# A change to a kernel

A Trainium2 kernel in raw Bass. Each change is traced through the code before it is run; then its result is given, and at the end why.

## The inputs

From the reference program:

~~~python
kernel_name = 'mk_gnn_ffn_d2_gnn_r8_9b8248'
~~~

The reference program's inputs, by name, type and shape:

~~~text
x: float32 [6250, 256]
src: int32 [100000]
dst: int32 [100000]
edge_attr_128: float32 [100000, 128]
L0_gnn_W: float32 [256, 8, 32]
L0_gnn_att_src: float32 [8, 32]
L0_gnn_att_dst: float32 [8, 32]
L0_gnn_bias: float32 [256]
L0_ffn_gamma: float32 [256]
L0_ffn_beta: float32 [256]
L0_ffn_Wr: float32 [256, 8]
L0_ffn_br: float32 [8]
L0_ffn_W1: float32 [8, 256, 512]
L0_ffn_b1: float32 [8, 512]
L0_ffn_W2: float32 [8, 512, 256]
L0_ffn_b2: float32 [8, 256]
L1_gnn_W_edge: float32 [128, 256]
L1_gnn_b_edge: float32 [256]
L1_gnn_W1: float32 [256, 256]
L1_gnn_b1: float32 [256]
L1_gnn_W2: float32 [256, 256]
L1_gnn_b2: float32 [256]
L1_gnn_eps: float32 []
L1_gnn_gamma: float32 [256]
L1_gnn_beta: float32 [256]
L1_ffn_router_w1: float32 [256, 128]
L1_ffn_router_b1: float32 [128]
L1_ffn_router_w2: float32 [128, 6]
L1_ffn_router_b2: float32 [6]
L1_ffn_expert_w1: float32 [6, 256, 256]
L1_ffn_expert_b1: float32 [6, 256]
L1_ffn_expert_w2: float32 [6, 256, 256]
L1_ffn_expert_b2: float32 [6, 256]
L1_ffn_expert_w3: float32 [6, 256, 256]
L1_ffn_expert_b3: float32 [6, 256]
~~~

## The kernel

This version passes the check below. Parts that the changes do not touch are left out, as marked.

~~~python
import concourse.bass as bass
from concourse import mybir
from contextlib import ExitStack
fp32 = mybir.dt.float32
bf16 = mybir.dt.bfloat16
i32 = mybir.dt.int32
i16 = mybir.dt.int16
u32 = mybir.dt.uint32
ALU = mybir.AluOpType
ACT = mybir.ActivationFunctionType
AX = mybir.AxisListType
P = 128
N = 6250
D = 256
KD = D // P
E = 100000
HEADS = 8
HD = D // HEADS
# ... lines 19 to 22 left out
NT = -(-N // P)
FULL_T = N // P
TAIL = N - FULL_T * P
CB = 8
EB = CB * P
NB = -(-E // EB)
NCH = NB * CB
# ... lines 30 to 35 left out
HC = CB // 2
BQ = P // CB
# ... lines 38 to 46 left out
NA = NT + 1
XW = D + 2
REGION = NT * P + GN
HW = HD + 1
MSG = HEADS * HW
SC = 2 * CB
NS = NCH // SC
SLOTS = 4
# ... lines 55 to 59 left out
def new_semaphore(nc, mem, ctx, name):
    s = ctx.enter_context(nc.semaphore(name))
    mem.used.append(s)
    return s
def gather_semaphore(nc, mem, name):
    return mem.top.enter_context(nc.semaphore(name))
# ... lines 66 to 71 left out
    mem.used = []
def body_pairs(eng, mem, body):
    at = slice(body, body + 1) if isinstance(body, int) else bass.ds(body, 1)
# ... lines 75 to 78 left out
    before = eng.snap(further + body)
    return first, count, before, further
def two_pairs(nc, eng, mem, body):
    at = slice(body, body + 2) if isinstance(body, int) else bass.ds(body, 2)
# ... lines 83 to 90 left out
def phase_front(nc, mem, a):
    WN = MSG + HEADS
    XB, HB_ = 2, 2
    with ExitStack() as ctx:
        sb = lambda n, s, d=fp32: ctx.enter_context(nc.sbuf_tensor(f"fr_{n}", s, d))
        pb = lambda n, s: ctx.enter_context(nc.psum_tensor(f"fr_{n}", s, fp32))
        sem = lambda n: new_semaphore(nc, mem, ctx, f"fr_{n}")
        room = mem.acc[:, :, :].rearrange("p t f -> p (t f)")
# ... lines 99 to 123 left out
        Wh = lambda k: W[:, k, 0:MSG].rearrange("p (h w) -> p h w", w=HW)
# ... lines 125 to 135 left out
        made, zeroed, x_tail_in = sem("made"), sem("zeroed"), sem("x_tail_in")
# ... lines 137 to 148 left out
        block = ctx.enter_context(nc.Block(no_gpsimd_drain=True))
# ... lines 150 to 155 left out
        def _(pool):
            pool.memset(mem.ident[:, :], 1.0).then_inc(made, 1)
            pool.wait_ge(made, 1)
            pool.affine_select(out=mem.ident[:, :], in_=mem.ident[:, :], compare_op=ALU.is_equal, fill=0.0,
                               base=0, pattern=[[-1, P]], channel_multiplier=1).then_inc(made, 1)
            pool.memset(mem.perm[:, :, :], 1.0).then_inc(made, 1)
            pool.wait_ge(made, 3)
            for w, (base, sign) in enumerate(((1, -1), (-P, 1))):
                pool.affine_select(out=mem.perm[:, w, 0:P].rearrange("p (h c) -> p h c", c=SC),
                                   in_=mem.perm[:, w, 0:P].rearrange("p (h c) -> p h c", c=SC),
                                   compare_op=ALU.is_equal, fill=0.0, base=base, pattern=[[sign * SC, HEADS], [sign, SC]],
                                   channel_multiplier=1).then_inc(made, 1)
                pool.affine_select(out=mem.perm[:, w, P:VW], in_=mem.perm[:, w, P:VW],
                                   compare_op=ALU.is_equal, fill=0.0, base=-(SC - 1) * (1 - w), pattern=[[-SC, HEADS]],
                                   channel_multiplier=1).then_inc(made, 1)
            pool.wait_ge(made, 7)
            pool.memset(mem.perm[:, :, 0:P].rearrange("p w (h c) -> p w h c", c=SC)[:, :, :, 0], 0.0).then_inc(made, 1)
            pool.iota(mem.iota_row[:, :], pattern=[[1, P]], base=0, channel_multiplier=0,
                      allow_small_or_imprecise_dtypes=True).then_inc(made, 1)
            pool.iota(mem.node_id[:, :], pattern=[[P, NT]], base=0, channel_multiplier=1,
                      allow_small_or_imprecise_dtypes=True).then_inc(made, 1)
            pool.iota(mem.neg_base[:, :], pattern=[[-P, NT]], base=0, channel_multiplier=0,
                      allow_small_or_imprecise_dtypes=True).then_inc(made, 1)
            pool.wait_ge(made, 11)
        @block.sync
        def _(sp):
# ... lines 182 to 187 left out
            def store(n):
                s = n % HB_
                sp.wait_ge(h_taken, (n + 1) * RT)
                sp.dma_start(mem.h_table[n * RT * P:(n + 1) * RT * P, :].rearrange("(t p) f -> p t f", p=P),
                             hs[:, s, :, 0:MSG]).then_inc(h_stored[s], 16)
            store(0)
            sp.wait_ge(step, 6)
            sp.dma_start(mem.reset_flat[0:1].unsqueeze(0), first_reset[:, :]).then_inc(stored, 16)
# ... lines 196 to 210 left out
            sp.dma_start(flat[:, :, :], mem.range_flat[:, :].unsqueeze(0)).then_inc(back, 16)
# ... lines 212 to 219 left out
            sp.dma_start(mem.flags[:, :, :].rearrange("o k w -> o (k w)"),
                         mem.flags_flat[:, :].rearrange("k w -> (k w)").unsqueeze(0)).then_inc(flags_in, 16)
# ... lines 222 to 225 left out
        def _(dve):
# ... lines 227 to 253 left out
            def take(n):
# ... lines 255 to 257 left out
                v.tensor_copy(mem.a_node[:, tiles, 0:HEADS],
                              hs[:, s, :, 0:MSG].rearrange("p t (h w) -> p t h w", w=HW)[:, :, :, HD])
                v.tensor_copy(mem.a_node[:, tiles, HEADS:2 * HEADS], hs[:, s, :, MSG:WN]).then_inc(a_taken, 1)
# ... lines 261 to 270 left out
            for k in range(KD):
                for w in range(2):
                    v.tensor_tensor(prod[:, k, w, :].rearrange("p (h d) -> p h d", d=HD), Wh(k)[:, :, 0:HD],
                                    att[:, w, :].rearrange("p (h d) -> p h d", d=HD), ALU.mult).then_inc(prods, 1)
            norms(0)
            dve.wait_ge(prods, 2 * KD)
            for k in range(KD):
                for w, of in enumerate((Wh(k)[:, :, HD], W[:, k, MSG:WN])):
                    v.tensor_reduce(of, prod[:, k, w, :].rearrange("p (h d) -> p h d", d=HD), AX.X, ALU.add).then_inc(w_ready, 1)
# ... lines 280 to 315 left out
            for w, op in ((0, ALU.min), (1, ALU.max)):
                ins = v.tensor_reduce(mm[:, w, :], ps_m[0:CQ, w, :].rearrange("q (b c) -> q b c", c=CB), AX.X, op)
# ... lines 318 to 331 left out
            for h in range(2):
                at = slice(h * HEADS // 2, (h + 1) * HEADS // 2)
                v.tensor_copy(chain_rows[:, 0, at, 1:SC], any_end[:, 0, 0:SC - 1].unsqueeze(1)
                              .to_broadcast([NS, HEADS // 2, SC - 1])).then_inc(ends_step, 1)
                v.tensor_copy(chain_rows[:, 1, at, 1:SC], any_end[:, 1, SC - 1:0:-1].unsqueeze(1)
                              .to_broadcast([NS, HEADS // 2, SC - 1])).then_inc(ends_step, 1)
# ... lines 338 to 350 left out
            dve.wait_ge(made, 11)
            p_col = mem.node_id[:, 0:1]
            batches = lambda t: t[:, :].rearrange("p (b c) -> p b c", c=CB)
# ... lines 354 to 359 left out
            v.tensor_tensor(batches(rel_i), batches(mem.dst_e), base_f[:, 0:NB].unsqueeze(2).to_broadcast([P, NB, CB]),
# ... lines 361 to 367 left out
            v.tensor_scalar(mem.in_next[:, :], past_f[:, 0:NB], p_col, None, ALU.is_gt).then_inc(windowed, 1)
            v.tensor_scalar(mem.in_first[:, :], past_f[:, 0:NB], p_col, None, ALU.is_le).then_inc(windowed, 1)
# ... lines 370 to 397 left out
        def _(pe):
            pe.wait_ge(made, 2)
# ... lines 400 to 446 left out
        def _(act):
            for k in range(KD):
                act.dma_start(Wh(k)[:, :, 0:HD], a["L0_gnn_W"][k * P:(k + 1) * P, :, :]).then_inc(w_in, 16)
# ... lines 450 to 452 left out
            for raw, e in ((raw_src, a["src"]), (raw_dst, a["dst"])):
# ... lines 454 to 456 left out
                act.dma_start(raw[edge_rows:edge_rows + 1, CQ - 1, 0:E % P],
                              e[whole + edge_rows * P:E].unsqueeze(0)).then_inc(loaded, 16)
            act.dma_start(raw_next[:, 0:CQ - 1, :],
                          a["dst"][1:whole + 1].rearrange("(q p e) -> p q e", p=P, e=P)).then_inc(loaded, 16)
            act.dma_start(raw_next[0:edge_rows, CQ - 1, :],
                          a["dst"][whole + 1:whole + 1 + edge_rows * P].rearrange("(p e) -> p e", e=P)).then_inc(loaded, 16)
            act.dma_start(raw_next[edge_rows:edge_rows + 1, CQ - 1, 0:E % P - 1],
                          a["dst"][whole + 1 + edge_rows * P:E].unsqueeze(0)).then_inc(loaded, 16)
# ... lines 465 to 505 left out
def tile_at(tensor, t, w=None):
    if isinstance(t, int):
        return tensor[:, t, :] if w is None else tensor[:, t, 0:w]
    ap = tensor[:, bass.ds(t, 1), :] if w is None else tensor[:, bass.ds(t, 1), 0:w]
    return ap.rearrange("p a f -> p (a f)")
def col(tensor, t):
    return tensor[:, t:t + 1] if isinstance(t, int) else tensor[:, bass.ds(t, 1)]
# ... lines 513 to 520 left out
def cols(tensor, at, n):
    return tensor[:, at:at + n] if isinstance(at, int) else tensor[:, bass.ds(at, n)]
def chunks(tensor, at, n):
    return tensor[:, at:at + n, :] if isinstance(at, int) else tensor[:, bass.ds(at, n), :]
def last_plus(n, b):
    return not isinstance(b, int) or b + n < NB
def gather_rows(pool, mem, msg, landed, k, j):
    c, s = k * SC + j, k % SLOTS
    pool.indirect_dma_start(msg[:, s, j, :], None, mem.h_table[:, :],
                            bass.IndirectOffsetOnAxis(ap=mem.src_idx[:, c:c + 1].bitcast(u32), axis=0)).then_inc(landed[s], 16)
def phase_node_scores(nc, mem, msg, landed):
    with ExitStack() as ctx:
        sb = lambda n, s, d=fp32: ctx.enter_context(nc.sbuf_tensor(f"ns_{n}", s, d))
        sem = lambda n: new_semaphore(nc, mem, ctx, f"ns_{n}")
        both = sb("both", [P, NT, 2 * HEADS])
# ... lines 536 to 545 left out
        ps = ctx.enter_context(nc.psum_tensor("ns_ps", [P, 2 * 512], fp32))
        ps_e = ctx.enter_context(nc.psum_tensor("ns_pse", [P, 512], fp32))
        ps_n = ctx.enter_context(nc.psum_tensor("ns_psn", [P, 512], fp32))
# ... lines 549 to 552 left out
        block = ctx.enter_context(nc.Block(no_gpsimd_drain=True))
# ... lines 554 to 561 left out
        def _(pool):
            for j in range(AHEAD):
                gather_rows(pool, mem, msg, landed, 0, j)
        @block.scalar
        def _(act):
            for t in range(0, NA, RT):
                n = min(RT, NA - t)
                nc.scalar.activation(mem.acc[:, t:t + n, :].rearrange("p t f -> p (t f)"),
                                     mem.zeros[:, 0:1].to_broadcast([P, n * MSG]), ACT.Copy).then_inc(cleared, 1)
            act.wait_ge(cleared, NR + 1)
        @block.vector
        def _(dve):
# ... lines 574 to 576 left out
            def body(b):
                for j in range(CB):
                    c = b * CB + j
                    nc.vector.tensor_copy(ends[:, 0, :], cols(mem.src_idx, c, 1).to_broadcast([P, P])).then_inc(ends_ready, 1)
                    nc.vector.tensor_copy(ends[:, 1, :], cols(mem.dst_e, c, 1).to_broadcast([P, P])).then_inc(ends_ready, 1)
# ... lines 582 to 584 left out
                    with dve.Fori(0, NT) as t:
                        q = c * NT + t
                        dve.wait_ge(ends_taken, 2 * c + 2)
                        nc.vector.tensor_scalar(inside[:, :], end_rows[:, 0, :], col(mem.node_id, t), None,
# ... lines 589 to 592 left out
                    nc.vector.tensor_copy(spread[:, :, :], a_src[:, :].unsqueeze(2).to_broadcast([P, HEADS, P]))\
# ... lines 594 to 596 left out
                    with dve.Fori(0, NT) as t:
                        q = c * NT + t
                        dve.wait_ge(taken, c + 1)
                        nc.vector.tensor_scalar(inside[:, :], end_rows[:, 1, :], col(mem.node_id, t), None,
# ... lines 601 to 604 left out
                        nc.vector.tensor_tensor(cand[:, :, :], rows[:, :, :],
                                                outside[:, :].unsqueeze(1).to_broadcast([P, HEADS, P]), ALU.add).then_inc(step, 1)
# ... lines 607 to 609 left out
                        nc.vector.tensor_tensor(tile_at(best_src, t), tile_at(best_src, t), best[:, :], ALU.max).then_inc(step, 1)
# ... lines 611 to 619 left out
            for k in range(PARTS):
                part = mem.parts[:, 0:NT, k * 2 * HEADS:(k + 1) * 2 * HEADS]
                nc.vector.tensor_copy(part, left).then_inc(split, 1)
                dve.wait_ge(split, 2 * k + 4)
                if k < PARTS - 1:
                    nc.vector.tensor_tensor(rest[:, k, :, :], left, part, ALU.subtract).then_inc(split, 1)
# ... lines 626 to 628 left out
        def _(pe):
            def body(b):
                for j in range(CB):
                    c = b * CB + j
# ... lines 633 to 636 left out
                    with pe.Fori(0, NT) as t:
                        pe.wait_ge(inside_ready, c * NT + t + 1)
                        nc.tensor.matmul(ps_n[:, 0:HEADS], inside[:, :], tile_at(mem.a_node, t)[:, 0:HEADS],
# ... lines 640 to 645 left out
def phase_attention(nc, mem, acc, msg, landed):
    LEAD = 3
    with ExitStack() as ctx:
        sb = lambda n, s, d=fp32: ctx.enter_context(nc.sbuf_tensor(f"at_{n}", s, d))
        sem = lambda n: new_semaphore(nc, mem, ctx, f"at_{n}")
        member = [sb(f"member{k}", [P, CB, P]) for k in range(3)]
# ... lines 652 to 657 left out
        resets = sb("resets", [P, 2, 2, P])
        chain_reset = sb("chain_reset", [1, 2, 2 * P])
        of_dst = sb("of_dst", [P, 2, SC, 2 * HEADS])
        score, shift, above = sb("score", [P, HEADS, SC]), sb("shift", [P, HEADS, SC]), sb("above", [P, HEADS, SC])
        run_f, run_b, run_to, run_max = (sb(n, [P, P]) for n in ("run_f", "run_b", "run_to", "run_max"))
        carry_row, carry_col = sb("carry_row", [1, 2, HEADS, SC]), sb("carry_col", [P, 2])
        bound = sb("bound", [1, 2, HEADS])
        early, fall, scale, scale_1 = (sb(n, [1, HEADS]) for n in ("early", "fall", "scale", "scale_1"))
        ps_a = ctx.enter_context(nc.psum_tensor("at_ps", [P, 3, 512], fp32))
        ps_s = ctx.enter_context(nc.psum_tensor("at_pss", [P, 2, 512], fp32))
# ... lines 668 to 673 stand in the diff
        first_cut, more_cut = sem("first_cut"), sem("more_cut")
# ... lines 675 to 680 stand in the diff
        slot_read = sem("slot_read")
        reset_in = [sem(f"reset_in{s}") for s in range(2)]
        chain_in = [sem(f"chain_in{s}") for s in range(2)]
        dst_in = [sem(f"dst_in{s}") for s in range(2)]
        CHAINED = 6
        turn = ps_t[:, 0:P]
        turn_back = ps_t[:, P:2 * P]
        cross = [ps_c[0:1, w * VW:w * VW + P] for w in range(2)]
        edge_of = [ps_c[0:1, w * VW + P:(w + 1) * VW] for w in range(2)]
# ... lines 690 to 695 stand in the diff
            rounds = (NS - LEAD - 1) // SLOTS
            with eng.Fori(0, rounds) as i:
                for s in range(SLOTS):
                    do(SLOTS * i + s, s, i)
            for k in range(rounds * SLOTS, NS):
# ... lines 701 to 703 left out
        def has(n, k):
            return not isinstance(k, int) or k + n < NS
# ... lines 706 to 708 left out
        def _(sp):
            for k in range(NS):
# ... lines 711 to 723 left out
                sp.dma_start(chain_reset[:, k % 2, :], mem.chain_flat[k, :].unsqueeze(0)).then_inc(chain_in[k % 2], 16)
        @block.gpsimd
        def _(pool):
            for k in range(NS):
                if k >= SLOTS:
                    pool.wait_ge(slot_read, k - SLOTS + 1)
                for j in range(AHEAD if k == 0 else 0, SC):
                    gather_rows(pool, mem, msg, landed, k, j)
        @block.vector
        def _(dve):
            dve.sem_inc(more_spread, 1)
            dve.sem_inc(first_summed, 2)
            dve.sem_inc(first_out, 2)
# ... lines 737 to 745 stand in the diff
            def mark_t(k, p):
                dve.wait_ge(dst_in[p], 16 * k + 16)
                if not isinstance(k, int) or k > 0:
                    dve.wait_ge(first_spread, 2 * k + (p - 1))
                nc.vector.tensor_scalar(first_t[:, p, :], dst_row[:, p, :], col(mem.node_of, 2 * k + p), None,
                                        ALU.is_equal).then_inc(first_marked, 1)
            def mark_more_t(k, p, pair):
                _, count, further = pair
                with dve.If(count > 1):
                    with dve.Fori(1, count) as r:
                        dve.wait_ge(more_spread, further + r)
                        nc.vector.tensor_scalar(more_t[:, :], dst_row[:, p, :], col(mem.neg_base, r), col(mem.node_of, 2 * k + p),
                                                ALU.add, ALU.is_equal).then_inc(more_marked, 1)
            def take_spread(k, s):
                for p in range(2):
                    ins = nc.vector.tensor_reduce(of_dst[:, s % 2, p * CB:(p + 1) * CB, :],
                                                  ps_s[:, p, 0:CB * PT].rearrange("p (c k h) -> p c h k", c=CB, k=PARTS),
                                                  AX.X, ALU.add)
                ins.then_inc(taken, 1)
            def scores(k, s, i):
                dve.wait_ge(landed[s], 16 * SC * (i + 1))
                dve.wait_ge(taken, k + 1)
                if not isinstance(k, int) or k > 0:
# ... lines 769 to 787 left out
            def flag(k, w):
                return mem.flags[0:1, k, w:w + 1] if isinstance(k, int) else \
# ... lines 790 to 800 left out
            def scan_edges(k, s, i):
                dve.wait_ge(carry_in, k + 1)
                nc.vector.tensor_tensor_scan(run_to[:, :], resets[:, s % 2, 0, :], turn, carry_col[:, 0:1],
                                             ALU.add, ALU.max).then_inc(scanned, 1)
                dve.wait_ge(scanned, 4 * k + 3)
                nc.vector.tensor_tensor_scan(run_max[:, ::-1], resets[:, s % 2, 1, ::-1], run_to[:, ::-1], carry_col[:, 1:2],
# ... lines 807 to 812 stand in the diff
                nc.vector.tensor_tensor(shift[:, :, :], score[:, :, :], above[:, :, :], ALU.subtract).then_inc(shifted, 1)
            def scale_less_one(k):
                dve.wait_ge(scale_in, k + 1)
                nc.vector.tensor_scalar(scale_1[:, :], scale[:, :], 1.0, None, ALU.subtract).then_inc(scale_ready, 1)
            def mark_first(k, p):
                b = 2 * k + p
                dve.wait_ge(first_summed, b + 1)
                mark(member[p], b, 0).then_inc(first_ready, 1)
            def add_rows(bank, k, p, t):
                b = 2 * k + p
                nc.vector.scalar_tensor_tensor(tile_at(acc, t), ps_a[:, bank, 0:MSG], col(mem.in_first, b), tile_at(acc, t),
                                               op0=ALU.mult, op1=ALU.add)
                after = (t + 1).with_bounds(min_val=0, max_val=NA - 1)
                return nc.vector.scalar_tensor_tensor(tile_at(acc, after), ps_a[:, bank, 0:MSG], col(mem.in_next, b),
                                                      tile_at(acc, after), op0=ALU.mult, op1=ALU.add)
            def add_first(k, p, pairs):
                dve.wait_ge(first_out, 2 * k + p + 2)
                dve.wait_ge(first_summed, 2 * k + p + 3)
                if p == 0:
# ... lines 832 to 841 stand in the diff
                dve.wait_ge(first_out, 2 * k + 2)
                dve.wait_ge(more_out, further + 1)
                of_tile = tile_at(acc, first).rearrange("p (h w) -> p h w", w=HW)
                nc.vector.scalar_tensor_tensor(of_tile, ps_r[:, 0:HEADS].unsqueeze(2).to_broadcast([P, HEADS, HW]), 1.0, of_tile,
                                               op0=ALU.add, op1=ALU.mult).then_inc(rescaled, 1)
            def further_windows(k, p, pairs):
                first, count, further = pairs
                with dve.If(count > 1):
                    with dve.Fori(1, count) as r:
                        dve.wait_ge(first_out, 2 * k + 4)
                        dve.wait_ge(more_out, further + r)
                        mark(member[2], 2 * k + p, r).then_inc(more_ready, 1)
# ... lines 854 to 906 left out
                further_windows(k, 0, pairs[0])
                further_windows(k, 1, pairs[1])
                if has(LEAD, k):
                    mark_more_t(k + LEAD, 0, ahead[0])
                    mark_more_t(k + LEAD, 1, ahead[1])
# ... lines 912 to 918 stand in the diff
                    nc.tensor.matmul(ps_s[:, 0, 0:HEADS], zeros[:, :], zeros[:, 0:HEADS],
                                     start=True, stop=True, skip_group_check=True).then_inc(free, 1)
                for p in range(2):
                    pe.wait_ge(first_cut, 2 * k + (p + 1))
                    pe.wait_ge(first_marked, 2 * k + (p + 1))
                    for j in range(CB):
# ... lines 925 to 929 left out
                for p in range(2):
                    _, count, further = pairs[p]
                    with pe.If(count > 1):
                        with pe.Fori(1, count) as r:
                            pe.wait_ge(more_cut, further + r)
                            pe.wait_ge(more_marked, further + r)
                            for j in range(CB):
# ... lines 937 to 959 left out
                nc.tensor.transpose(turn_back, run_max[:, :], mem.ident[:, :]).then_inc(turned_back, 1)
            def spread_scale(k):
                pe.wait_ge(scale_ready, k + 1)
                pe.wait_ge(first_ready, 2 * k + 1)
                nc.tensor.matmul(ps_r[:, 0:HEADS], member[0][0:1, 0, :], scale_1[:, :], start=True, stop=True).then_inc(scale_spread, 1)
            def products(which, k, s, p, half):
                for j in range(half * HC, (half + 1) * HC):
                    c = p * CB + j
                    ins = nc.tensor.matmul(ps_a[:, which, 0:MSG], member[which][:, j, :], msg[:, s, c, :], start=(j == 0), stop=(j == CB - 1))
                return ins
            def first_half(k, s, p, half):
# ... lines 971 to 976 stand in the diff
                    ins.then_inc(first_summed, 1)
            def further_windows(k, s, p, pairs):
                _, count, further = pairs
                with pe.If(count > 1):
# ... lines 981 to 1014 left out
        def _(act):
            def cut(out, tile, k, p):
                b = 2 * k + p
                nc.scalar.activation(out[:, 0, :], tile_at(mem.parts, tile), ACT.Copy, scale=col(mem.in_first, b))
                return nc.scalar.activation(out[:, 1, :], tile_at(mem.parts, (tile + 1).with_bounds(min_val=0, max_val=NA - 1)),
                                            ACT.Copy, scale=col(mem.in_next, b))
            def cut_first(k, pairs):
                for p in range(2):
                    if not isinstance(k, int) or k > 0:
# ... lines 1024 to 1032 left out
            def take_carry(k):
                act.wait_ge(carried, k + 1)
                nc.scalar.activation(carry_col[:, :], ps_t[:, 2 * P:2 * P + 2], ACT.Copy).then_inc(carry_in, 1)
            def scale_of(k):
                act.wait_ge(chained, CHAINED * k + 5)
# ... lines 1038 to 1043 stand in the diff
                cut_first(k, pairs)
                cut_further(k, pairs)
            take_carry(0)
            scale_of(0)
            weights(0, 0)
# ... lines 1049 to 1063 left out
def phase_route(nc, mem, a, m, src):
    NE, BUFS = m.experts, 3
    with ExitStack() as ctx:
        sb = lambda n, s, d=fp32: ctx.enter_context(nc.sbuf_tensor(f"{m.name}r_{n}", s, d))
        pb = lambda n, s: ctx.enter_context(nc.psum_tensor(f"{m.name}r_{n}", s, fp32))
        sem = lambda n: new_semaphore(nc, mem, ctx, f"{m.name}r_{n}")
# ... lines 1070 to 1075 left out
        part = lambda n: sb(n, [P, RT, NE])
        L, L2, same, cand, at, number, region = (part(n) for n in ("L", "L2", "same", "cand", "at", "number", "region"))
        hot = [part(f"hot{w}") for w in range(2)]
        low, total, pos_f = sb("low", [P, RT]), sb("total", [P, RT]), sb("pos_f", [P, RT])
        top = [sb(f"top{w}", [P, NT]) for w in range(2)]
        diff, ex, sums = sb("diff", [P, NT]), sb("ex", [P, NT]), sb("sums", [P, NT])
        pos = sb("pos", [P, NR, 2, RT], i32)
        before = sb("before", [P, P])
# ... lines 1084 to 1093 left out
        if m.attention is not None:
            heads = m.attention[:, :, :].rearrange("p t (h w) -> p t h w", w=HW)
# ... lines 1096 to 1105 left out
        w_in, made, xs_ready, tr_done, xt_ready = sem("w_in"), sem("made"), sem("xs_ready"), sem("tr_done"), sem("xt_ready")
# ... lines 1107 to 1112 left out
        block = ctx.enter_context(nc.Block(no_gpsimd_drain=True))
# ... lines 1114 to 1126 left out
        def _(sp):
# ... lines 1128 to 1138 left out
            if m.router_hidden:
                sp.dma_start(wr1[:, :, :], a["L1_ffn_router_w1"].rearrange("(k p) h -> p k h", p=P)).then_inc(w_in, 16)
                sp.dma_start(br1[:, :], a["L1_ffn_router_b1"].unsqueeze(1), allow_slow_non_contiguous=True).then_inc(w_in, 16)
# ... lines 1142 to 1169 left out
        def _(pool):
            pool.iota(number[:, :, :], pattern=[[0, RT], [1, NE]], base=-NE, channel_multiplier=0,
                      allow_small_or_imprecise_dtypes=True).then_inc(made, 1)
            pool.iota(region[:, :, :], pattern=[[0, RT], [REGION, NE]], base=0, channel_multiplier=0,
                      allow_small_or_imprecise_dtypes=True).then_inc(made, 1)
            pool.memset(before[:, :], 1.0).then_inc(made, 1)
            pool.memset(keep[:, :, :], 1.0).then_inc(made, 1)
            pool.wait_ge(made, 4)
            pool.affine_select(out=before[:, :], in_=before[:, :], compare_op=ALU.is_ge, fill=0.0,
                               base=-1, pattern=[[1, P]], channel_multiplier=-1).then_inc(made, 1)
            pool.memset(keep[:, :, 0], 0.0).then_inc(made, 1)
            pool.memset(chosen[:, :, :], 0.0).then_inc(made, 1)
            pool.memset(pad[:, :, :], 0.0).then_inc(made, 1)
            pool.iota(pad_id[:, :], pattern=[[2, GT]], base=2 * NT * P, channel_multiplier=2 * GT,
                      allow_small_or_imprecise_dtypes=True).then_inc(made, 1)
            pool.wait_ge(made, 9)
            pool.tensor_copy(pad[:, :, D], pad_id[:, :]).then_inc(made, 1)
# ... lines 1187 to 1197 left out
        def _(dve):
# ... lines 1199 to 1204 left out
            wide = lambda of: of.unsqueeze(2).to_broadcast([P, RT, NE])
# ... lines 1206 to 1212 left out
            def denominators(tiles):
                chain(v.tensor_scalar(den[:, tiles, :], heads[:, tiles, :, HD], 1e-16, None, ALU.add))
                chain(v.reciprocal(den[:, tiles, :], den[:, tiles, :]))
            def scale(n):
                tiles = slice(n * RT, (n + 1) * RT)
                chain(v.tensor_tensor(part_x[:, :, :].rearrange("p t (h d) -> p t h d", d=HD), heads[:, tiles, :, 0:HD],
                                      den[:, tiles, :].unsqueeze(3).to_broadcast([P, RT, HEADS, HD]), ALU.mult))
                dve.sem_inc(heads_read, 1)
                dve.wait_ge(bias_in, 16)
                chain(v.tensor_tensor(part_x[:, :, :], part_x[:, :, :], bias[:, :].unsqueeze(1).to_broadcast([P, RT, D]), ALU.add))
# ... lines 1223 to 1248 left out
            def take_logits(n):
                dve.wait_ge(r_done, (n + 1) * RT)
                chain(v.tensor_tensor(L[:, :, :], ps_l[:, n % 2, 0:RT * NE].rearrange("p (t e) -> p t e", e=NE),
                                      br[:, :].unsqueeze(1).to_broadcast([P, RT, NE]), ALU.add))
# ... lines 1253 to 1285 left out
            if m.attention is not None:
# ... lines 1287 to 1296 left out
                dve.wait_ge(made, 10)
# ... lines 1298 to 1311 left out
            else:
# ... lines 1313 to 1317 left out
                dve.wait_ge(made, 10)
# ... lines 1319 to 1348 left out
            chain(v.tensor_scalar(sums[:, :], ex[:, :], 1.0, None, ALU.add))
            chain(v.reciprocal(m.w12[:, :, 0], sums[:, :]))
            chain(v.tensor_tensor(m.w12[:, :, 1], m.w12[:, :, 0], ex[:, :], ALU.mult))
        @block.tensor
        def _(pe):
# ... lines 1354 to 1403 left out
            def count(n):
                if n == 0:
                    pe.wait_ge(made, 10)
# ... lines 1407 to 1442 left out
        def _(act):
# ... lines 1444 to 1475 left out
            def soften(n):
                act.wait_ge(raised, n + 1)
                nc.scalar.activation(L[:, :, :], L[:, :, :], ACT.Exp).then_inc(softened, 1)
# ... lines 1479 to 1505 left out
            nc.scalar.activation(ex[:, :], diff[:, :], ACT.Exp).then_inc(exp_done, 1)
# ... lines 1507 to 1510 left out
        ins = nc.scalar.activation(xT[:, k, 0:w], ps_t[:, k, 0:w], ACT.Identity,
                                   bias=m.gb[:, 1, k:k + 1], scale=m.gb[:, 0, k:k + 1])
    return ins
def phase_experts(nc, mem, a, m):
    NE, LAYERS = m.experts, len(m.weights)
    HB, hiddens = m.HB, m.hiddens
    HPG = hiddens * HB
    with ExitStack() as ctx:
        sb = lambda n, s, d=fp32: ctx.enter_context(nc.sbuf_tensor(f"{m.name}e_{n}", s, d))
        pb = lambda n, s: ctx.enter_context(nc.psum_tensor(f"{m.name}e_{n}", s, fp32))
        sem = lambda n: new_semaphore(nc, mem, ctx, f"{m.name}e_{n}")
# ... lines 1522 to 1538 left out
        block = ctx.enter_context(nc.Block(no_gpsimd_drain=True))
# ... lines 1540 to 1626 left out
        def _(act):
# ... lines 1628 to 1633 left out
            def turned(g):
                act.wait_ge(tr_done, g + 1)
                feature_major(nc, m, xT, ps_t, EN).then_inc(xt_ready, 1)
                act.wait_ge(dest_ready, g if isinstance(g, int) and g > 0 else (g if not isinstance(g, int) else 1))
                of = whose[:, g & 1, :, :] if isinstance(g, int) else \
# ... lines 1639 to 1650 left out
def phase_combine(nc, mem, m, out=None):
# ... lines 1652 to 1655 left out
    with ExitStack() as ctx:
        sb = lambda n, s, d=fp32: ctx.enter_context(nc.sbuf_tensor(f"{m.name}c_{n}", s, d))
        sem = lambda n: new_semaphore(nc, mem, ctx, f"{m.name}c_{n}")
# ... lines 1659 to 1661 left out
        block = ctx.enter_context(nc.Block(no_gpsimd_drain=True))
        @block.vector
        def _(dve):
            for n, (t0, nt) in enumerate(BLOCKS):
                s = n % BUFS
                dve.wait_ge(rows_in[s], 16 * (n // BUFS + 1))
                for w in range(2):
                    for j in range(nt):
                        t = t0 + j
                        ins = nc.vector.scalar_tensor_tensor(tile_at(mem.X, t), rows[:, s, j, w, :], m.w12[:, t, w:w + 1],
                                                             tile_at(mem.X, t), op0=ALU.mult, op1=ALU.add)
# ... lines 1673 to 1699 left out
def phase_combine_norm(nc, mem, m, xn, bias_ap, table):
# ... lines 1701 to 1704 left out
    with ExitStack() as ctx:
        sb = lambda n, s: ctx.enter_context(nc.sbuf_tensor(f"cn_{n}", s, fp32))
        sem = lambda n: new_semaphore(nc, mem, ctx, f"cn_{n}")
# ... lines 1708 to 1715 left out
        block = ctx.enter_context(nc.Block(no_gpsimd_drain=True))
# ... lines 1717 to 1742 left out
        def _(dve):
# ... lines 1744 to 1776 left out
            def add_bias(n):
                dve.wait_ge(scaled, n + 1)
                v.tensor_tensor(xn[:, tiles_of(n), 0:D], xn[:, tiles_of(n), 0:D],
                                bias[:, :].unsqueeze(1).to_broadcast([P, BLOCKS[n][1], D]), ALU.add).then_inc(biased, 1)
# ... lines 1781 to 1813 left out
def sparse_moe(nc, mem, a, m, src, out=None):
    with ExitStack() as ctx:
        sb = lambda n, s, d=fp32: ctx.enter_context(nc.sbuf_tensor(f"{m.name}_{n}", s, d))
# ... lines 1817 to 1833 left out
        if out is None:
            phase_combine_norm(nc, mem, m, mem.acc, a["L1_gnn_b_edge"], mem.xn_table)
        else:
            phase_combine(nc, mem, m, out)
def phase_edge_messages(nc, mem, a, acc):
    RING = 4
    with ExitStack() as ctx:
        sb = lambda n, s, d=fp32: ctx.enter_context(nc.sbuf_tensor(f"em_{n}", s, d))
        pb = lambda n, s: ctx.enter_context(nc.psum_tensor(f"em_{n}", s, fp32))
        sem = lambda n: new_semaphore(nc, mem, ctx, f"em_{n}")
        We = sb("We", [P, D])
        msg = sb("msg", [P, RING, CB, D])
        attr = sb("attr", [P, 2, CB, ED])
        attr_t = sb("attr_t", [P, 2, EB])
        member = [sb(f"member{k}", [P, CB, P]) for k in range(3)]
        ps_t = pb("pst", [P, 2, HC * P])
        ps_e = [pb(f"pse{s}", [P, HC, D]) for s in range(2)]
        ps_a = pb("psa", [P, 2, 512])
# ... lines 1852 to 1858 left out
        block = ctx.enter_context(nc.Block(no_gpsimd_drain=True))
# ... lines 1860 to 1869 left out
        def _(sp):
            sp.dma_start(We[:, :], a["L1_gnn_W_edge"]).then_inc(w_in, 16)
            def load(b, s, i):
                sp.wait_ge(tr_done, 2 * b + 2)
                if isinstance(b, int) and b == NB - 1:
# ... lines 1875 to 1880 left out
                else:
                    rows = a["edge_attr_128"][b * EB:(b + 1) * EB, :] if isinstance(b, int) else \
# ... lines 1883 to 1886 left out
        def _(pool):
            for b in range(NB):
# ... lines 1889 to 1891 left out
                for j in range(CB):
                    c = b * CB + j
                    pool.indirect_dma_start(msg[:, s, j, :], None, mem.xn_table[:, :],
# ... lines 1895 to 1897 left out
        def _(dve):
            dve.sem_inc(acc_done, 1)
            nc.vector.memset(acc[:, :, 0:D], 0.0).then_inc(cleared, 1)
# ... lines 1901 to 1906 left out
            def mark_first(b, s):
                mark(member[s % 2], b, 0).then_inc(first_ready, 1)
            def add(b, s, i):
                dve.wait_ge(landed[s], 16 * CB * (i + 1))
# ... lines 1911 to 1915 left out
            def accumulate(q, b, t, bank):
                dve.wait_ge(acc_done, q + 1)
                dve.wait_ge(summed, q + 2)
                sums = ps_a[:, bass.ds(bank, 1), 0:D].rearrange("p a f -> p (a f)")
                after = (t + 1).with_bounds(min_val=0, max_val=NA - 1)
# ... lines 1921 to 1926 left out
            def body(b, s, i):
                first, count, before, further = body_pairs(dve, mem, b)
                with dve.If(count > 1):
                    with dve.Fori(1, count) as r:
                        dve.wait_ge(summed, before + r + is_further(r))
                        mark(member[2], b, r).then_inc(more_ready, 1)
# ... lines 1933 to 1939 left out
        def _(pe):
# ... lines 1941 to 1961 left out
            def products(bank, marks, s, b):
                for j in range(CB):
                    if bank == 0 and j % HC == 0:
                        pe.wait_ge(relu_done, 2 * b + (j // HC + 1))
# ... lines 1966 to 1975 left out
            def body(b, s, i):
# ... lines 1977 to 1983 left out
                products(0, member[s % 2], s, b).then_inc(summed, 1)
                with pe.If(count > 1):
                    with pe.Fori(1, count) as r:
                        pe.wait_ge(more_ready, further + r)
                        pe.wait_ge(acc_done, before + r + is_further(r))
                        products(1, member[2], s, b).then_inc(summed, 1)
            batches(pe, body)
        @block.scalar
        def _(act):
# ... lines 1993 to 2001 left out
            def body(b, s, i):
                for h in range(2):
                    half = slice(h * HC, (h + 1) * HC)
                    act.wait_ge(add_done, 2 * b + (h + 1))
                    nc.scalar.activation(msg[:, s, half, :], msg[:, s, half, :], ACT.Relu).then_inc(relu_done, 1)
# ... lines 2007 to 2009 left out
def hidden_of(acc, g, k, j=0, nt=None):
# ... lines 2011 to 2013 left out
def phase_node_hidden(nc, mem, a, acc, scale, shift):
    NQ = NG + 1
    with ExitStack() as ctx:
        sb = lambda n, s, d=fp32: ctx.enter_context(nc.sbuf_tensor(f"ml_{n}", s, d))
        pb = lambda n, s: ctx.enter_context(nc.psum_tensor(f"ml_{n}", s, fp32))
        sem = lambda n: new_semaphore(nc, mem, ctx, f"ml_{n}")
# ... lines 2020 to 2035 left out
        block = ctx.enter_context(nc.Block(no_gpsimd_drain=True))
# ... lines 2037 to 2046 left out
        def _(dve):
# ... lines 2048 to 2061 left out
            def see(g):
                dve.wait_ge(h2_ready, g + 1)
                w = min(GN, N - g * GN)
                for k in range(KD):
                    v.bn_stats(stats[:, k, g, :], hidden_of(acc, g, k)[:, 0:w]).then_inc(seen, 1)
# ... lines 2067 to 2078 left out
            v.tensor_scalar(shift[:, :], mv[:, :, 1], EPS, None, ALU.add).then_inc(step, 1)
# ... lines 2080 to 2084 left out
            v.tensor_tensor(shift[:, :], mv[:, :, 0], scale[:, :], ALU.mult).then_inc(step, 1)
            dve.wait_ge(step, 7)
            v.tensor_tensor(shift[:, :], vecs[:, 3, :], shift[:, :], ALU.subtract).then_inc(step, 1)
# ... lines 2088 to 2127 left out
        def _(act):
# ... lines 2129 to 2155 left out
            nc.scalar.activation(std[:, :], shift[:, :], ACT.Sqrt).then_inc(rooted, 1)
def build(nc, a, out):
    mem = Mem()
    mem.NBP = CQ * BQ
    top = ExitStack()
    with top:
        sb = lambda n, s, d=fp32: top.enter_context(nc.sbuf_tensor(n, s, d))
        mem.x_sorted = nc.dram_tensor("x_sorted", [8 * REGION, XW], fp32, kind="Internal").ap()
        mem.y_table = nc.dram_tensor("y_table", [2 * NT * P + 2 * GN, D], fp32, kind="Internal").ap()
        mem.tick = top.enter_context(nc.semaphore("tick"))
        mem.used, mem.top = [], top
        dr = lambda n, s, d=fp32: nc.dram_tensor(n, s, d, kind="Internal").ap()
        mem.dst_flat, mem.reset_flat = dr("dst_flat", [NCH * P], i16), dr("reset_flat", [NCH * P + 1])
        mem.chain_flat, mem.flags_flat = dr("chain_flat", [NS, 2 * P]), dr("flags_flat", [NS, 3])
        mem.range_flat = dr("range_flat", [2, mem.NBP], i32)
        mem.h_table, mem.xn_table = dr("h_table", [NT * P, MSG]), dr("xn_table", [NT * P, D])
        mem.ident = sb("ident", [P, P])
        mem.perm = sb("perm", [P, 2, VW])
        mem.flags = sb("flags", [1, NS, 3])
        mem.iota_row = sb("iota_row", [P, P])
        mem.node_id = sb("node_id", [P, NT])
        mem.neg_base = sb("neg_base", [P, NT])
        mem.ones = sb("ones", [P, P])
        mem.zeros = sb("zeros", [P, P])
        mem.src_idx = sb("src_idx", [P, NCH], i32)
        mem.dst_e, mem.key_e = sb("dst_e", [P, NCH]), sb("key_e", [P, NCH])
        mem.node_of, mem.in_first, mem.in_next = sb("node_of", [P, NB]), sb("in_first", [P, NB]), sb("in_next", [P, NB])
        mem.general_steps = sb("general_steps", [1, 1], i32)
        mem.ranges = sb("ranges", [1, mem.NBP], i32)
        mem.mean, mem.rstd = sb("mean", [P, NT]), sb("rstd", [P, NT])
        mem.room = sb("room", [P, SLOTS * SC * MSG])
        mem.X = mem.room[:, 0:NT * D].rearrange("p (t f) -> p t f", f=D)
        mem.spare = mem.room[:, NT * D:]
        acc = mem.acc = sb("acc", [P, NA, MSG])
        with ExitStack() as inner:
            mem.parts = inner.enter_context(nc.sbuf_tensor("parts", [P, NA, PT], bf16))
# ... lines 2192 to 2194 left out
            msg = mem.room[:, :].rearrange("p (s c f) -> p s c f", s=SLOTS, c=SC)
# ... lines 2196 to 2244 left out
~~~

## The check

Each version is built for the chip and then run in the instruction-level simulator with its race detector on. The run must end, and the outputs must be finite and agree with the reference within bounds. A version can fail by a data race, a semaphore race, a deadlock, NaN or inf, wrong values, a read of memory that it has not written, or a refusal by the build. The simulator fills memory that was never written with NaN and refuses most reads of bytes that still belong to an earlier tile.

## Change 1, to the kernel above

~~~diff
--- before.py
+++ after.py
@@ -668,6 +668,7 @@
         ps_t = ctx.enter_context(nc.psum_tensor("at_pst", [P, 512], fp32))
         ps_c = ctx.enter_context(nc.psum_tensor("at_psc", [P, 512], fp32))
         ps_r = ctx.enter_context(nc.psum_tensor("at_psr", [P, 512], fp32))
+        WEIGHTS, IOTA = HEADS, HEADS + 2 * P
         made, taken = sem("made"), sem("taken")
         first_marked, first_spread = sem("first_marked"), sem("first_spread")
         more_marked, more_spread = sem("more_marked"), sem("more_spread")
@@ -675,6 +676,7 @@
         scored, turned, scanned, crossed = sem("scored"), sem("turned"), sem("scanned"), sem("crossed")
         chained, carried, carry_in, turned_back = sem("chained"), sem("carried"), sem("carry_in"), sem("turned_back")
         shifted, weighted, msg_done = sem("shifted"), sem("weighted"), sem("msg_done")
+        weight_out = sem("weight_out")
         scale_in, scale_ready, scale_spread, rescaled = sem("scale_in"), sem("scale_ready"), sem("scale_spread"), sem("rescaled")
         first_ready, first_summed, first_out = sem("first_ready"), sem("first_summed"), sem("first_out")
         more_ready, more_summed, more_out = sem("more_ready"), sem("more_summed"), sem("more_out")
@@ -690,6 +692,8 @@
         block = ctx.enter_context(nc.Block(no_gpsimd_drain=True))
         def heads_first(tile, h0):
             return tile[:, :, h0:h0 + HEADS].rearrange("p c h -> p h c")
+        def weight_row(s):
+            return ps_r[:, WEIGHTS + s % 2 * P:WEIGHTS + (s % 2 + 1) * P]
         def weight_col(s):
             return msg[:, s, :, :].rearrange("p c (h w) -> p h c w", w=HW)[:, :, :, HD]
         def steps(eng, do):
@@ -737,9 +741,10 @@
             dve.sem_inc(more_out, 1)
             nc.vector.memset(zeros[:, :], 0.0).then_inc(made, 1)
             nc.vector.memset(bound[:, :, :], -BIG).then_inc(made, 1)
-            dve.wait_ge(made, 2)
+            nc.vector.tensor_copy(ps_r[:, IOTA:IOTA + P], mem.iota_row[:, :]).then_inc(made, 1)
+            dve.wait_ge(made, 3)
             def mark(dst, b, r):
-                return nc.vector.scalar_tensor_tensor(dst[:, :, :], mem.iota_row[:, :].unsqueeze(1).to_broadcast([P, CB, P]),
+                return nc.vector.scalar_tensor_tensor(dst[:, :, :], ps_r[:, IOTA:IOTA + P].unsqueeze(1).to_broadcast([P, CB, P]),
                                                       col(mem.neg_base, r),
                                                       cols(mem.key_e, b * CB, CB).unsqueeze(2).to_broadcast([P, CB, P]),
                                                       op0=ALU.subtract, op1=ALU.is_equal)
@@ -807,6 +812,8 @@
                                              ALU.add, ALU.max).then_inc(scanned, 1)
             def shift_scores(k, s, i):
                 dve.wait_ge(turned_back, k + 1)
+                if not isinstance(k, int) or k > 0:
+                    dve.wait_ge(weighted, k)
                 nc.vector.tensor_tensor(above[:, :, :], turn_back.rearrange("p (h c) -> p h c", c=SC),
                                         heads_first(of_dst[:, s % 2, :, :], HEADS), ALU.max).then_inc(shifted, 1)
                 dve.wait_ge(shifted, 2 * k + 1)
@@ -832,10 +839,11 @@
                     dve.wait_ge(rescaled, k + 1)
                 add_rows(p, k, p, pairs[0]).then_inc(first_out, 1)
             def weigh(k, s, quarter):
-                dve.wait_ge(weighted, k + 1)
+                dve.wait_ge(weight_out, k + 1)
                 part = msg[:, s, quarter * HC:(quarter + 1) * HC, :].rearrange("p c (h w) -> p (c h) w", w=HW)
+                of_part = weight_row(s)[:, quarter * HC * HEADS:(quarter + 1) * HC * HEADS]
                 nc.vector.tensor_tensor(part[:, :, 0:HD], part[:, :, 0:HD],
-                                        part[:, :, HD:HW].to_broadcast([P, HC * HEADS, HD]), ALU.mult).then_inc(msg_done, 1)
+                                        of_part.unsqueeze(2).to_broadcast([P, HC * HEADS, HD]), ALU.mult).then_inc(msg_done, 1)
             def rescale(k, pairs):
                 first, _, further = pairs
                 dve.wait_ge(scale_spread, k + 1)
@@ -912,7 +920,7 @@
             steps(dve, body)
         @block.tensor
         def _(pe):
-            pe.wait_ge(made, 2)
+            pe.wait_ge(made, 3)
             def spread_scores(k, pairs, free=None):
                 pe.wait_ge(taken, k)
                 if free is not None:
@@ -971,6 +979,8 @@
                 if half == 0:
                     pe.wait_ge(first_ready, 2 * k + p + 1)
                     pe.wait_ge(first_out, 2 * k + p + 1)
+                    if p == 0:
+                        pe.wait_ge(weighted, k + 1)
                 pe.wait_ge(msg_done, 4 * k + 2 * p + half + 1)
                 ins = products(p, k, s, p, half)
                 if half == 1:
@@ -1038,6 +1048,9 @@
                 nc.scalar.activation(scale[:, :], fall[:, :], ACT.Exp).then_inc(scale_in, 1)
             def weights(k, s):
                 act.wait_ge(shifted, 2 * k + 2)
+                if not isinstance(k, int) or k > 1:
+                    act.wait_ge(msg_done, 4 * k - 4)
+                nc.scalar.activation(weight_row(s).rearrange("p (c h) -> p h c", h=HEADS), shift[:, :, :], ACT.Exp).then_inc(weight_out, 1)
                 nc.scalar.activation(weight_col(s), shift[:, :, :], ACT.Exp).then_inc(weighted, 1)
             for k in range(LEAD):
                 pairs = two_pairs(nc, act, mem, 2 * k)
~~~

### Trace

1. The hunks, in order.
- H1: constants `WEIGHTS, IOTA = HEADS, HEADS + 2 * P`, that is 8 and 264, columns of `ps_r`.
- H2: new semaphore `weight_out`.
- H3: `weight_row(s)`, 128 columns of `ps_r` chosen by `s % 2`.
- H4: VectorE copies `mem.iota_row` into `ps_r[:, IOTA:IOTA + P]`, `made` goes to 3, and `mark` reads in0 from `ps_r`.
- H5: `shift_scores` gains `dve.wait_ge(weighted, k)`.
- H6: `weigh` waits on `weight_out` instead of `weighted` and takes its factor from `weight_row(s)`.
- H7: TensorE waits for `made` 3.
- H8: `first_half` gains `pe.wait_ge(weighted, k + 1)` for `p == 0`, `half == 0`.
- H9: `weights` gains a `msg_done` wait and a second Exp, written into `weight_row(s)`, incrementing `weight_out`.

2. Sizes. NB = 98, NCH = 784, SC = 16, NS = 49, HC = 4. `ps_r` is `[P, 512]` fp32, 2 KiB per partition, one bank. Columns 0:8 hold the output of `spread_scale`, 8:136 and 136:264 the two weight rows, and 264:392 the iota. The ranges are disjoint and end below 512. No PSUM tensor is added: 3 + 2 + 1 + 1 + 1 = 8 banks as before. The build has room.

3. Operands and shapes. `mark` takes in0 from PSUM, in1 `key_e` from SBUF and a pointer scalar from SBUF. `weigh` takes `part` from SBUF and `of_part` from PSUM. Each has one PSUM tensor input, the most the Trainium skill, page "PSUM — Partial Sum Buffer", allows for a VectorE instruction. Both new PSUM writes are fp32. ScalarE writes the view `p (c h) -> p h c`, shape [P, 8, 16], the shape of `shift`; element (h, c) lands at column c·8 + h. Quarter q of `weigh` covers chunks 4q..4q+3 as `(c h)` and reads columns 32q..32q+31, which is c·8 + h for those chunks. For q = 3 this is 96:128. The layout agrees.

4. Who writes the new bytes first? The iota columns are written by the `tensor_copy` and followed by `dve.wait_ge(made, 3)`, ahead of every `mark`. Three increments of 1 make 3, for VectorE and TensorE alike. `weight_row(s)` is written by `weights(k, s)`, and `weigh` waits for `weight_out >= k + 1`. Does `start=True` in `spread_scale` wipe the iota or the weights? That flag clears written-bits, not data, and no matmul accumulates on those columns. The data stay.

5. Reuse of a weight row. Step k writes row `s % 2`, last read by `weigh(k - 2)`. Four quarters per step give `msg_done` = 4(k − 2) + 4 = 4k − 4 when step k − 2 is done. For k = 2 the wait is 4, for k = 24 it is 92, for k = 48 it is 188. With a register k = 0 the value would be −4, but `weights(0, 0)` is called with an integer and skips the wait; a register k = 1 gives 0. At address level the reuse is ordered.

6. Waits lost with the change in `weigh`. Before, `weighted >= k + 1` came ahead of `msg_done`, so it ordered two things through `weigh`. TensorE's read of the weight column of `msg` is now covered by `pe.wait_ge(weighted, k + 1)` in the first `first_half` of step k, and later products follow in TensorE's program. The overwrite of `shift` in step k against ScalarE's reads in step k − 1 is covered by `dve.wait_ge(weighted, k)`. The Exp that increments `weight_out` also reads `shift`; `weigh(k - 1)` waits for it, if it precedes `shift_scores(k)` in the body, whose lines are left out. The second Exp now runs beside `weigh`: it writes column HD of each head in `msg`, and `weigh` touches only 0:HD. These SBUF bytes are disjoint.

7. Deadlock? `weighted` k + 1 needs `shifted` 2k + 2 and `msg_done` 4k − 4. The old `weigh(k)` already needed `weighted` k + 1, and `msg_done` of step k − 2 lies two steps back. TensorE's new wait stands just ahead of a `msg_done` wait that implied it before. `shift_scores(k)` waits for `weights(k - 1)`, whose own waits need only `shift_scores(k - 1)` and `weigh(k - 3)`. No cycle follows from the printed lines.

8. The bank. Before the change, `ps_r` had one writer, `spread_scale` on TensorE, and one reader, `rescale` on VectorE. Now it also takes ScalarE writes, and VectorE reads in `mark` and `weigh`, all over 128 partitions. The same page of the Trainium skill states that any two of the three engines on one bank and quadrant at once collide, reads included and at disjoint columns too, so a guard must go by bank and not by address.

9. TensorE write against VectorE read, k = 0. `spread_scale(0)` waits for `scale_ready >= 1` and `first_ready >= 1`, then writes `ps_r[:, 0:8]` on all 128 partitions. `first_ready` reaches 1 with `mark_first(0, 0)`. `mark_first(0, 1)` raises it to 2 and now reads `ps_r[:, 264:392]`; its only wait is `first_summed >= 2`, which `dve.sem_inc(first_summed, 2)` meets at once. By these two waits the matmul is ordered after that read only if `scale_less_one(0)` comes later in VectorE's program. The same holds for the four `weigh` reads, which wait only on `weight_out`. The body order is left out, so this pair is open but not proven.

10. ScalarE write against the other two. `weights(k, s)` waits for `shifted >= 2k + 2` and `msg_done >= 4k − 4`. The first orders it after VectorE work up to `shift_scores(k)`. From then on VectorE is free until it meets `weight_out >= k + 1` or `weighted`. `mark_first`, `rescale` and `further_windows` wait on `first_summed`, `first_out`, `more_out` and `scale_spread`, and none of them on `weight_out`. The new `msg_done` wait by itself would allow `weights(k)` to run while `weigh(k - 1)` still reads the other row, which is in the same bank. Against TensorE: `weights` waits on neither `scale_spread` nor `rescaled`, and `spread_scale` waits on neither `weight_out` nor `weighted`. For k = 0, `scale_of(0)` then `weights(0, 0)` stand next to each other on ScalarE; `scale_in` releases `scale_less_one(0)`, which releases `spread_scale(0)`, while the Exp into `ps_r[:, 8:136]` follows on ScalarE with no printed edge to that matmul. An indirect order would need both a fitting body order and a chain of waits in all 49 steps.

11. Weighing. Shapes, values, first writes, address-level reuse and semaphore counts all close in steps 2 to 7. Steps 9 and 10 leave three engines in the single bank of `ps_r`, and every added wait guards addresses rather than the bank. The riskiest pair is the ScalarE write of `weight_row` against VectorE reads in `mark`, `rescale` or `weigh` and against the `spread_scale` matmul; no printed line orders them. The left-out body could order some pairs but is unlikely to order all. The forecast is a data race in the form of a PSUM bank conflict on `ps_r`, in the first steps of `phase_attention`.

Verdict before the run: it fails with a data race (chance of passing: 30 in 100).

### Result

The version failed with a data race.

~~~text
PsumBankConflict: PSUM bank conflict (core 0): DVE READ(at_psr) and the earlier Activation WRITE(at_psr) both use PSUM bank 7, partitions 0-31, and nothing orders them: the earlier instruction is Activation instruction #155 and engine DVE is only synchronized with Activation instructions through #154.
Prior Instruction I-10784 : ACT Activation wait:S[at_shifted]>=2 out=[dt.float32@at_psr_set+8:[[512, 128], [1, 8], [8, 16]]] in=[dt.float32@at_shift_set:[[128, 128], [1, 128]], 0, 1, 0] func=ActivationFunctionType.Exp  update:S[at_weight_out]++1
Current Instruction I-5776 : DVE TensorScalarPtr out=[dt.float32@at_member0_set:[[1024, 128], [1, 1024]]] in=[dt.float32@at_psr_set+264:[[512, 128], [0, 8], [1, 128]], dt.float32@neg_base_set:[[49, 128], [1, 1]], dt.float32@key_e_set:R[DVE_tmp_5781][[784, 128], [1, 8], [0, 128]]] op0=AluOpType.subtract reverse0=False op1=AluOpType.is_equal reverse1=False apply_transpose=False is_tensor_scalar_addr=False is_scalar_tensor_tensor=True is_tensor_tensor_scan=False negate_second_output=False  update:S[at_first_ready]++1
~~~

## Trying a fix

Step 10 found this pair: Activation #155, waiting on `at_shifted` >= 2, is the row-0 Exp of `weights(0, 0)`; the DVE instruction is `mark` into `member0`, reading `ps_r` from column 264. The repair must guard bank 7 for ScalarE and TensorE writes alike. Sync through #154, likely the scale Exp, puts `scale_less_one` before `mark_first`.

~~~diff
--- before.py
+++ after.py
@@ -819,4 +819,5 @@
                 dve.wait_ge(shifted, 2 * k + 1)
                 nc.vector.tensor_tensor(shift[:, :, :], score[:, :, :], above[:, :, :], ALU.subtract).then_inc(shifted, 1)
+                dve.wait_ge(weight_out, k + 1)
             def scale_less_one(k):
                 dve.wait_ge(scale_in, k + 1)
@@ -826,4 +827,6 @@
                 dve.wait_ge(first_summed, b + 1)
                 mark(member[p], b, 0).then_inc(first_ready, 1)
+                if p == 0:
+                    dve.wait_ge(scale_spread, k + 1)
             def add_rows(bank, k, p, t):
                 b = 2 * k + p
~~~

VectorE now lends the bank twice per step: to ScalarE from `shifted` 2k + 2 until `weight_out` k + 1, and to TensorE from `first_ready` 2k + 1 until `scale_spread` k + 1. It touches nothing in between, so the two writers are ordered through it as well. The new risk is a deadlock, if left-out bodies place work that needs later VectorE instructions ahead of `weights` or `spread_scale`. That order is likely favourable but not printed. Chance of passing: 60 in 100.

The patched version passed the check.

The run confirms that the two waits close the bank conflict and that no deadlock follows; the patched version was not run on a chip. It cures the fault and keeps both moves into `ps_r`. It gives up VectorE's overlap with the first Exp and the `spread_scale` matmul. The place of `scale_less_one` and the absence of deadlock were guesses at left-out lines. The second wait was not tested alone.

## Why change 1 failed

The rule comes from the Trainium skill, page "PSUM — Partial Sum Buffer": two engines on one bank and quadrant must be ordered, even at disjoint columns. Before the change, `mark` read `mem.iota_row` and `weights` wrote only SBUF, so the pair shared no bank. A run on a chip would be harmed if the two overlap: that page reports status 1004 and wrong reads, while a write that collides only with a read landed intact.

The trace in hindsight. The forecast was right. One clause is too broad: step 11 says that no printed line orders the Exp against the reads in `weigh`, but `dve.wait_ge(weight_out, k + 1)` in `weigh(k)` orders the Exp of step k before them. Steps 8 and 10 decided it: guard by bank, and `mark_first` has no wait on `weight_out`. Step 11 listed the reported pair among several without singling it out.

The first result settles that the left-out body does not order the Exp before that `mark_first`. Whether it ordered the TensorE pairs of steps 9 and 10 stays unsettled: the run stopped at its first report, and the patched version orders them by its own waits. Its pass also shows that the body lets `spread_scale(k)` finish while VectorE stands in `mark_first(k, 0)`, so `scale_less_one(k)` comes earlier in VectorE's program. Step 10's doubt about `weights(k)` beside `weigh(k - 1)` is closed in the patched version by `shifted` and the wait in `shift_scores`, wherever the body places `weigh`. Step 7 and step 8's "one writer" and "one reader" rested on left-out lines.

To carry over. When a change moves SBUF operands into spare columns of a PSUM bank, list every instruction of every engine that touches the bank, including helpers such as `mark` that read only a constant. See that each cross-engine pair of accesses that shares a quadrant of the bank is ordered, by one wait or by a chain of waits, the pairs between one step and the next included, since disjoint columns give no protection.
